# A change to a kernel

A Trainium2 kernel in raw Bass. Each change is traced through the code before it is run; then its result is given, and at the end why.

## The inputs

From the reference program:

~~~python
kernel_name = 'mk_adaln_ffn_d1_seqx_r4_50c2d7'
_drawn_inputs = setup_inputs
def setup_inputs(seed: int=0):
    np.random.seed(seed)
    _w = jnp.asarray
    def _rec_inputs():
        import jax
        import jax.numpy as jnp
        _rk = jax.random.key(seed)
        x = -1.394e-06 + 0.9999 * jax.random.normal(jax.random.fold_in(_rk, 1), (16, 256, 512), jnp.float32)
        _lenS = 256 - jax.random.randint(jax.random.fold_in(_rk, 7), (16,), 0, max(1, 256 // 4) + 1, jnp.int32)
        _lenS2 = 256 - jax.random.randint(jax.random.fold_in(_rk, 8), (16,), 0, max(1, 256 // 4) + 1, jnp.int32)
        cond_2048 = -0.00499425 + 1.0058 * jax.random.normal(jax.random.fold_in(_rk, 11), (16, 512), jnp.float32)
        return (x, cond_2048)
    x, cond_2048 = _rec_inputs()
    def _L0_cond_setup():
        import jax, jax.numpy as jnp
        import numpy as np
        B, T, D = (16, 128, 512)
        key = jax.random.key(seed)
        k0, k1, k2, k3 = jax.random.split(key, 4)
        scale = 1.0 / np.sqrt(D)
        return {'initial_state': jax.random.normal(k0, (B, D), jnp.float32), 'inputs': jax.random.normal(k1, (B, T, D), jnp.float32), 'W_ih': jax.random.normal(k2, (D, 3 * D), jnp.float32) * scale, 'W_hh': jax.random.normal(k3, (D, 3 * D), jnp.float32) * scale, 'b_ih': jnp.zeros((3 * D,), jnp.float32), 'b_hh': jnp.zeros((3 * D,), jnp.float32)}
    _L0_cond_all = _L0_cond_setup()
    _L0_cond_in = {k: v for k, v in _L0_cond_all.items() if k in ('W_ih', 'W_hh', 'b_ih', 'b_hh')}
    del _L0_cond_all
    def _L0_ffn_setup():
        import jax, jax.numpy as jnp
        import numpy as np
        NUM_EXPERTS = 16
        C = 1.0
        key = jax.random.key(seed)
        k1, k2, k3 = jax.random.split(key, 3)
        b, s, h = (4, 512, 512)
        return {'x': jax.random.normal(k1, (b, s, h), dtype=jnp.float32), 'router_w': jax.random.normal(k2, (h, NUM_EXPERTS), dtype=jnp.float32) * 0.02, 'router_b': jnp.zeros((NUM_EXPERTS,), dtype=jnp.float32), 'expert_w': jax.random.normal(k3, (h, h), dtype=jnp.float32) * 0.02, 'expert_b': jnp.zeros((h,), dtype=jnp.float32)}
    _L0_ffn_all = _L0_ffn_setup()
    _L0_ffn_in = {k: v for k, v in _L0_ffn_all.items() if k in ('router_w', 'router_b', 'expert_w', 'expert_b')}
    del _L0_ffn_all
    return {'x': x, 'cond_2048': cond_2048, 'L0_cond_W_ih': _L0_cond_in['W_ih'], 'L0_cond_W_hh': _L0_cond_in['W_hh'], 'L0_cond_b_ih': _L0_cond_in['b_ih'], 'L0_cond_b_hh': _L0_cond_in['b_hh'], 'L0_ffn_router_w': _L0_ffn_in['router_w'], 'L0_ffn_router_b': _L0_ffn_in['router_b'], 'L0_ffn_expert_w': _L0_ffn_in['expert_w'], 'L0_ffn_expert_b': _L0_ffn_in['expert_b']}
def setup_inputs(seed=0):
    import zlib
    import numpy as np
    out = dict(_drawn_inputs(seed))
    spreads = {'L0_cond_b_ih': (0.0, 0.8),
     'L0_cond_b_hh': (0.0, 0.8),
     'L0_ffn_router_b': (0.0, 0.8),
     'L0_ffn_expert_b': (0.0, 0.718)}
    factors = {'cond_2048': 8.0, 'L0_cond_W_hh': 4.561, 'L0_ffn_router_w': 3.627}
    for name, (base, spread) in spreads.items():
        noise = np.random.default_rng([zlib.crc32(name.encode()), seed]).standard_normal(out[name].shape)
        drawn = base * np.exp(spread * noise) if base else spread * noise
        out[name] = jnp.asarray(drawn.astype(out[name].dtype))
    for name, factor in factors.items():
        out[name] = (out[name] * factor).astype(out[name].dtype)
    return out
~~~

## The kernel

This version passes the check below. Parts that the changes do not touch are left out, as marked.

~~~python
import concourse.bass as bass
from concourse import mybir
from contextlib import ExitStack
def gru_expert_choice_kernel(nc, x, cond, w_ih, w_hh, b_ih, b_hh, router_w, router_b, expert_w, expert_b, out):
    F32, F16, BF16, U16 = mybir.dt.float32, mybir.dt.float16, mybir.dt.bfloat16, mybir.dt.uint16
    ALU = mybir.AluOpType
    ACT = mybir.ActivationFunctionType
    AX = mybir.AxisListType
    B, T, D = x.shape
    NE = router_w.shape[1]
    P = 128
    Q = 32
    J = P // Q
    K = D // P
    KH = K // 2
    G = 3
    S = Q // B
    TT = P // B
    NT = T // TT
    NB = T // S
    CAP = (B * T) // NE
    NG = 4
    NI = P // NE
    QUAD = 4
    SEG = B * NG
    HC = KH * Q
    IN, R_, Z_, HN = 0, HC, 2 * HC, 3 * HC
    GC = 4 * HC
    PAIRS = 3
    GROUP = 2 * S
    GROUPS = T // GROUP
    UPPER_ROUNDS, LOWER_ROUNDS = 14 // 2, 16 // 2
# ... lines 33 to 37 left out
    IN_LOOP = 12
# ... lines 39 to 44 left out
    ROUTER_AT = {t: [(t // (QUAD * TT) - 1, kc) for kc in range(K) if (t // (QUAD * TT) - 1, kc) not in LATER]
                 for t in range(QUAD * TT, T, QUAD * TT)}
    ROUTER_AT.update({t: [chunk] for t, chunk in zip([t for t, i in SLOTS_AT.items() if SLOTS[i % len(SLOTS)] == 2], LATER)})
    ROUTER_ORDER = [0, 1, 3, 2, 5, 6, 4, 7]
    TAIL_PAIRS = 2
    PLAIN = IN_LOOP + 2 * TAIL_PAIRS
    TAIL_ORDER = [(0, "P5"), (1, "P5"), (0, "P1"), (1, "P1"), (0, "P2"), (0, "P6"), (1, "P2"), (1, "P6"),
                  (0, "P3"), (0, "P7"), (1, "P3"), (1, "P7"), (0, "P4"), (1, "P4")]
    TAIL_UNITS = 4 * len(TAIL_ORDER)
# ... lines 54 to 64 stand in the diff
    FAR = 8192.0
    SCALE = 2.0 ** 64
    BY_TOKEN = "p (b g t) -> p b g t"
    HALVES = [slice(0, D // 2), slice(D // 2, D)]
    FFN_LOADS = (3 + NI + K) * 16
    X_DMAS = J * S * 16
    x_blocks = x.rearrange("b (n r j) (k i c) -> n i r b (j k) c", j=J, r=S, k=K, i=J)
    x_rows = x.rearrange("b (n t) d -> n b t d", t=TT)
    out_rows = out.rearrange("b (n t) d -> n b t d", t=TT)
    ctx = ExitStack()
    with ctx:
        def sb(name, shape, dt=F32):
            return ctx.enter_context(nc.sbuf_tensor(name, shape, dt))
# ... lines 78 to 84 left out
        wr = sb("wr", [P, 2, K, Q])
# ... lines 86 to 88 left out
        zeros = sb("zeros", [P, SEG])
# ... lines 90 to 93 left out
        xS = sb("xS", [P, 2, 4, KH, 2, Q])
# ... lines 95 to 104 left out
        zT = [sb(f"zT{a}", [P, KH, Q]) for a in range(2)]
        nT = [sb(f"nT{a}", [P, KH, Q]) for a in range(2)]
# ... lines 107 to 114 left out
        ones = tile(NT - 4)[0:1, P:P + Q]
# ... lines 116 to 136 left out
        prefix_ends = columns_of_wih[:, (1 + G) * D + TT - 1:(2 + G) * D:TT]
        prefix_starts = columns_of_wih[:, (1 + G) * D - 1:(2 + G) * D - 1:TT]
        lower = free[7].bitcast(U16)[:, 0:D]
        junk = [free[9].bitcast(U16)[:, 0:D], free[10].bitcast(U16)[:, 0:D], free[11].bitcast(U16)[:, 0:D], free[8].bitcast(U16)[:, 0:D]]
        scores_by_expert = sb("scores_by_expert", [P, D])
        Sc = scores_by_expert[:, :]
        upper_bits = sb("upper_bits", [P, D], U16)
        upper = upper_bits[:, :]
        junk_first = sb("junk_first", [P, 3 * P], U16)
        by_token_scores = sb("by_token_scores", [P, P])
# ... lines 147 to 152 stand in the diff
        thr_upper = sb("thr_upper", [P, 1])
        thr_lower = sb("thr_lower", [P, 1])
        thr = sb("thr", [P, 1])
        target = sb("target", [P, 3])
        cand = sb("cand", [P, 3])
        steps = sb("steps", [P, 2, 6])
        base = sb("base", [P, 3])
        thr_away = sb("thr_away", [P, 1])
        beyond = sb("beyond", [P, 1])
        edge = sb("edge", [P, 1])
        cnt = sb("cnt", [P, 3], F16)
        cnt_beyond = sb("cnt_beyond", [P, 2], F16)
        cnt_first = sb("cnt_first", [P, NG, 3], F16)
        reached = sb("reached", [P, 3])
# ... lines 167 to 175 stand in the diff
        ffn_ps = pb("ffn_ps", [P, D])
# ... lines 177 to 184 stand in the diff
        def routed(*quads):
            return 1 + max(ROUTER_ORDER.index(quad) for quad in quads)
        tail_banks = [gates[2], gates[0]]
        tail_p5 = [left, right]
        def bank(n):
            return ffn_ring[(n - PLAIN - 1) % BANKS]
# ... lines 191 to 260 left out
        soft = sem("soft")
# ... lines 262 to 266 left out
        cnt_all = sem("cnt_all")
# ... lines 268 to 275 left out
        R_ready = sem("R_ready")
        R_summed = sem("R_summed")
# ... lines 278 to 284 left out
        ctx.enter_context(nc.allow_low_precision(reason="whole numbers of at most D, exact in float16"))
        block = ctx.enter_context(nc.Block())
        @block.sync
        def _(sp):
            def load_x(n):
                for i in range(J):
                    for r in range(S):
                        rows = slice(Q * i + B * r, Q * i + B * (r + 1))
                        sp.dma_start(x_in[rows, n % 2, :].rearrange("p (jk c) -> p jk c", c=Q),
# ... lines 294 to 304 left out
            for hi in range(2):
                sp.dma_start(wr[:, hi, :, hi * NE:(hi + 1) * NE],
# ... lines 307 to 324 left out
            rounds = UPPER_ROUNDS + LOWER_ROUNDS
# ... lines 326 to 339 left out
        def _(pool):
            step = 0
            def then_step(ins):
                nonlocal step
                step += 1
                ins.then_inc(masks_step, 1)
                pool.wait_ge(masks_step, step)
            def fill(out_, columns, p):
                return nc.gpsimd.affine_select(out=out_, in_=out_, pattern=[*[[0, c] for c in columns], [-1, NE]],
                                               compare_op=ALU.not_equal, fill=1.0, base=-p, channel_multiplier=1)
            nc.gpsimd.memset(ones, 1.0).then_inc(ones_ready, 1)
            then_step(nc.gpsimd.memset(ident, 0.0))
            nc.gpsimd.affine_select(out=ident, in_=ident, pattern=[[-1, P]], compare_op=ALU.not_equal, fill=1.0, base=0,
                                    channel_multiplier=1).then_inc(ident_ready, 1)
# ... lines 354 to 363 stand in the diff
                    if j + 1 < J:
# ... lines 365 to 370 stand in the diff
                                    fill=0.0, base=NE - 1, channel_multiplier=-1).then_inc(masks_ready, 1)
        @block.scalar
        def _(act):
            act.dma_start(bih[:, 0, :], b_ih.rearrange("(o g c) -> o g c", o=1, g=G)[:, 2]).then_inc(b_loaded, 16)
            act.dma_start(bih[:, 1:, :], b_ih.rearrange("(o g c) -> o g c", o=1, g=G)[:, 0:2]).then_inc(b_loaded, 16)
# ... lines 376 to 383 left out
            def begin_group(g):
                preset_hn(gates[2 * g % PAIRS][1], 1)
                preset_bank(gates[2 * g % PAIRS][0], 0).then_inc(first_preset, 1)
            def copy_p1(g):
                act.wait_ge(p1_done, g)
                first, second = gates[2 * g % PAIRS]
                nc.scalar.activation(second[:, IN:HN], first[:, IN:HN], ACT.Copy).then_inc(p1_copied, 1)
            def copy_p6(g):
                third, fourth = gates[(2 * g + 1) % PAIRS]
# ... lines 393 to 397 left out
                nc.scalar.activation(third[:, IN:HN], gates[2 * g % PAIRS][1][:, IN:HN], ACT.Copy).then_inc(p6_copied, 1)
            def take_p5(g):
                act.wait_ge(p5_done, g)
                nc.scalar.activation(p5[:, :], gates[(2 * g + 1) % PAIRS][1][:, IN:HN], ACT.Copy).then_inc(p5_taken, 1)
            def take_p7(g):
                act.wait_ge(p7_done, g)
                nc.scalar.activation(p7[:, :], gates[(2 * g + 1) % PAIRS][0][:, IN:HN], ACT.Copy).then_inc(p7_taken, 1)
            def tanh_rz(t, a):
                act.wait_ge(gh_done[a], t + 1)
                nc.scalar.activation(th[a][:, :, :].rearrange("p g c -> p (g c)"), gates[t // S % PAIRS][a][:, R_:HN], ACT.Tanh,
# ... lines 408 to 411 left out
            def preset_ffn(n):
                if n == PLAIN + 1:
                    act.wait_ge(shared_taken, TAIL_PAIRS)
                elif IN_LOOP <= n - BANKS < IN_PSUM:
                    act.wait_ge(ffn_stored, n - BANKS - IN_LOOP + 1)
                nc.scalar.activation(bank(n)[:, :], be[:, :], ACT.Copy).then_inc(ffn_preset, 1)
            def store_ffn(n):
                if n < PLAIN:
                    pair, second = (n - IN_LOOP) // 2, (n - IN_LOOP) % 2
                    act.wait_ge(tail_done, max(TAIL_ORDER.index((pair, p)) for p in (("P4", "P7") if second else ("P3", "P2"))) + 1)
                    act.wait_ge(tail_copied, TAIL_COPIES.index((pair, 2)) + 1)
                    source = tail_banks[pair][second]
                else:
                    act.wait_ge(ffn_done, n - PLAIN + 1)
                    source = bank(n)
                act.wait_ge(log_done, routed(n // QUAD))
                nc.scalar.activation(tile(n), source[:, :], ACT.Copy).then_inc(ffn_stored, 1)
# ... lines 429 to 447 left out
            def preset_right(of):
                nc.scalar.activation(right, of, ACT.Copy).then_inc(right_preset, 1)
# ... lines 450 to 491 left out
            for a in range(2):
                nc.scalar.activation(bias[:, a, :], gates[0][a][:, 0:GC], ACT.Copy).then_inc(bias_ready, 1)
            act.wait_ge(bias_ready, 2)
            for a in range(2):
                preset_bank(gates[1][a], a).then_inc(preset[a], 1)
# ... lines 497 to 532 left out
            preset_ffn(PLAIN)
# ... lines 534 to 541 left out
            def count_beyond(half, key):
                act.wait_ge(beyond_ready, half + 1)
                nc.scalar.activation(junk[3], key, ACT.Sign, bias=beyond[:, :],
                                     accum_out=cnt_beyond[:, half:half + 1]).then_inc(cnt_act, 1)
            for r in range(1, UPPER_ROUNDS + LOWER_ROUNDS + 1):
                if r == UPPER_ROUNDS + 1:
                    count_beyond(0, upper)
                    act.wait_ge(key_ready, NG + 1)
                if r == 1:
                    count_first_third(NG - 1)
                else:
                    count_third(r, upper if r <= UPPER_ROUNDS else lower)
# ... lines 554 to 579 stand in the diff
                if OUT_ORDER[i] >= IN_PSUM and OUT_ORDER[i] + BANKS < NT + 1:
                    act.wait_ge(out_ready, i + 1)
                    preset_ffn(OUT_ORDER[i] + BANKS)
                if i % 2:
                    act.wait_ge(out_ready, i + 1)
                    if i < NT - 1:
# ... lines 586 to 589 left out
        def _(pe):
            def by_tile(w, kc, a):
                return w[:, kc, 0:G, a * HC * J:(a + 1) * HC * J].rearrange("p g (k j c) -> p j g k c", j=J, c=Q)
            def project(q, a, kc):
                for j in range(J):
                    mm = nc.tensor.matmul(gates[q][a][Q * j:Q * (j + 1), IN:HN].rearrange("b (g k c) -> b g k c", g=G, k=KH),
                                          xT[:, 0, kc, Q * q:Q * (q + 1)], by_tile(wih, kc, a)[:, j],
                                          start=False, stop=(kc == K - 1), skip_group_check=True)
                return mm
            def product(ps, rows, columns):
                for k in range(KH):
                    for j in range(J):
                        mm = nc.tensor.matmul(ps[Q * j:Q * (j + 1), IN:HN].rearrange("b (g k c) -> b g k c", g=G, k=KH),
                                              rows(k), columns(k, j), start=False, stop=(k == KH - 1), skip_group_check=True)
                return mm
            def part(half, a):
                return lambda k, j: by_tile(wih, half * KH + k, a)[:, j]
            def t3(k, j):
                return wih[:, 0:G, G, k * HC * J:(k + 1) * HC * J].rearrange("p g (k j c) -> p j g k c", j=J, c=Q)[:, j]
            def w_sum(i):
                return lambda k, j: w_sums[:, i, k, :, :].rearrange("p g (k j c) -> p j g k c", j=J, c=Q)[:, j]
            def x_part(g, block, half):
                n, first = g // 2, (g % 2 * 2 + block) * Q
                return lambda k: xT[:, n % 2, half * KH + k, first:first + Q]
            def x_sum(g, i):
                return lambda k: xS[:, g // 2 % 2, i - 1, k, g % 2, :]
            def products(t):
                g, s = t // GROUP + 1, t % GROUP
                if s == 0 and g > 1:
                    pe.wait_ge(p7_added, g - 1)
                    product(gates[(2 * g - 1) % PAIRS][0], x_part(g - 1, 1, 1), w_sum(1))
                if g == GROUPS:
                    return
                first, second = gates[2 * g % PAIRS]
                third, fourth = gates[(2 * g + 1) % PAIRS]
# ... lines 625 to 644 left out
            def recurrent(t, a, kc):
                s = t % S
                rows = B if s == 0 else Q
                if t == 0:
                    columns = h0_t[:, kc * B:(kc + 1) * B]
                else:
                    end = PAD + (t - 1) // TT * D + (kc + 1) * P
                    columns = tok[:, end - rows * TT + (t - 1) % TT:end:TT]
                for j in range(J):
                    mm = nc.tensor.matmul(gates[t // S % PAIRS][a][Q * j:Q * j + rows, R_:GC].rearrange("b (g k c) -> b g k c", g=G, k=KH),
                                          columns, by_tile(whh, kc, a)[:, j],
                                          start=False, stop=(kc == K - 1), skip_group_check=True)
                if kc == K - 1:
                    mm.then_inc(gh_done[a], 1)
# ... lines 659 to 679 left out
            def pair_slot(i):
# ... lines 681 to 706 left out
                for u in range(sum(SLOTS[:at]), sum(SLOTS[:at + 1])):
# ... lines 708 to 710 left out
                    for j in range(J):
                        mm = nc.tensor.matmul((right if p % 2 else left)[Q * j:Q * (j + 1), cols],
                                              rows[:, k * P + Q * j:k * P + Q * (j + 1)], columns[:, k, cols],
                                              start=False, stop=(k == KH - 1), skip_group_check=True)
                mm.then_inc(slot_done, 1)
            def paired(unit):
# ... lines 717 to 723 left out
                if part == 0:
# ... lines 725 to 727 left out
                    elif p == "P1":
# ... lines 729 to 740 left out
                for j in range(J):
                    mm = nc.tensor.matmul(to[Q * j:Q * (j + 1), cols], rows[:, k * P + Q * j:k * P + Q * (j + 1)], columns[:, k, cols],
                                          start=False, stop=(k == KH - 1), skip_group_check=True)
                if part == 3:
                    mm.then_inc(tail_done, 1)
            unit = 0
            def expert(units, widest=1):
                nonlocal unit
                last = min(unit + units, TAIL_UNITS + (NT - 1 - PLAIN) * UNITS)
# ... lines 750 to 752 left out
                while unit < last:
                    n, kc, quarter = PLAIN + (unit - TAIL_UNITS) // UNITS, (unit - TAIL_UNITS) % UNITS // 4, unit % 4
# ... lines 755 to 757 left out
                    if kc == 0 and quarter == 0:
                        pe.wait_ge(ffn_preset, n - PLAIN + 1)
                    for j in range(J):
                        mm = nc.tensor.matmul(bank(n)[Q * j:Q * (j + 1), cols], tile(n)[:, kc * P + Q * j:kc * P + Q * (j + 1)],
                                              we[:, kc, cols], start=False, stop=(kc == K - 1), skip_group_check=True)
                    if kc == K - 1 and quarter + width == 4:
                        mm.then_inc(ffn_done, 1)
            def last_tile():
                n = NT - 1
                for half, cols in enumerate(HALVES):
                    pe.wait_ge(ffn_preset, n + half - PLAIN + 1)
                    for kc in range(K):
                        for j in range(J):
                            mm = nc.tensor.matmul(bank(n + half)[Q * j:Q * (j + 1), cols], tile(n)[:, kc * P + Q * j:kc * P + Q * (j + 1)],
                                                  we[:, kc, cols], start=False, stop=(kc == K - 1), skip_group_check=True)
                    mm.then_inc(last_done, 1)
            def router_last_step():
                for kc in range(K):
                    if kc % KH == 0:
                        pe.wait_ge(h_ready[kc // KH], T)
                    mm = nc.tensor.matmul(log_ps[P - Q:P, NG - 1, TT - 1:P:TT], wr[:, 1, kc, :],
                                          tile(NT - 1)[:, kc * P + TT - 1:(kc + 1) * P:TT],
                                          start=False, stop=(kc == K - 1), skip_group_check=True)
                mm.then_inc(log_done, 1)
            def router(t, quad, kc):
                g, hi = quad // 2, quad % 2
# ... lines 784 to 786 left out
                for j in range(J):
                    known = TT - 1 if quad * QUAD + j == NT - 1 else TT
                    mm = nc.tensor.matmul(log_ps[Q * j:Q * (j + 1), g, :].rearrange("e (b t) -> e b t", b=B)[:, :, 0:known],
                                          wr[:, hi, kc, :],
                                          tile(quad * QUAD + j)[:, kc * P:(kc + 1) * P].rearrange("p (b t) -> p b t", b=B)[:, :, 0:known],
                                          start=False, stop=(kc == K - 1), skip_group_check=True)
                if kc == K - 1 and quad < NT // QUAD - 1:
                    mm.then_inc(log_done, 1)
            def set_bits(ps):
                for j in range(J):
                    mm = nc.tensor.matmul(ps[Q * j:Q * (j + 1), :], zeros16[:, 0:Q], zeros16[:, :], start=True, stop=True,
                                          skip_group_check=True)
                return mm
            pe.wait_ge(zeros16_ready, 1)
            for ps in (ffn_ps, gates[2][0], gates[0][0], gates[0][1], gates[1][0], gates[1][1], gates[2][1],
# ... lines 802 to 805 left out
            for k in range(K):
                mm = nc.tensor.matmul(ffn_ps[:, k * P:(k + 1) * P], x_first[:, k * P:(k + 1) * P], ident,
                                      start=False, stop=True, skip_group_check=True)
            mm.then_inc(x_first_turned, 1)
            pe.wait_ge(h0_loaded, 16)
            for k in range(K):
                mm = nc.tensor.matmul(gates[2][0][:, k * B:(k + 1) * B], h0[:, k * P:(k + 1) * P], ident[0:B, 0:B],
                                      start=False, stop=True, skip_group_check=True)
            mm.then_inc(h0_turned, 1)
            pe.wait_ge(ones_ready, 1)
            pe.wait_ge(b_loaded, 3 * 16)
            for a in range(2):
                for b, first in ((bih, IN), (bhh, R_)):
                    for j in range(J):
                        mm = nc.tensor.matmul(gates[0][a][Q * j:Q * (j + 1), first:first + G * HC]
                                              .rearrange("b (g k c) -> b g k c", g=G, k=KH), ones,
                                              b[:, :, a * HC * J:(a + 1) * HC * J].rearrange("p g (k j c) -> p j g k c", j=J, c=Q)[:, j],
                                              start=False, stop=(b is bhh), skip_group_check=True)
            mm.then_inc(bias_summed, 1)
            pe.wait_ge(xT_ready, K)
            for q in range(2):
                for a in range(2):
                    pe.wait_ge(bias_ready if q == 0 else preset[a], a + 1 if q == 0 else 1)
                for kc in range(K):
                    pe.wait_ge(wih_turned, kc + 1)
                    for a in range(2):
                        mm = project(q, a, kc)
                    if q == 1 and kc == KH - 1:
                        mm.then_inc(plain_used, 1)
            pe.wait_ge(pad_cleared, 1)
            for t in range(T):
# ... lines 837 to 839 left out
                if t == QUAD * TT:
# ... lines 841 to 851 left out
                if t >= T - GROUP:
                    expert(LAST_UNITS[t % GROUP])
            expert(2)
            router_last_step()
            expert(SOFTMAX_UNITS)
            def sum_by_expert(ps, of, mask=same_expert):
                for j in range(J):
                    mm = nc.tensor.matmul(ps[Q * j:Q * (j + 1), :], mask[:, Q * j:Q * (j + 1)], of,
                                          start=True, stop=True, skip_group_check=True)
                return mm
            def sum_counts(r, third):
                pe.wait_ge(cnt_act, third - 1)
                pe.wait_ge(cnt_own, r - 1)
                sum_by_expert(cnt_ps, cnt[:, :]).then_inc(cnt_all, 1)
            def sum_beyond(half, counted):
                expert(BEYOND_UNITS[half][0], widest=4)
                pe.wait_ge(cnt_act, counted - 1)
                sum_by_expert(cnt_beyond_ps[half], cnt_beyond[:, half:half + 1]).then_inc(cnt_all, 1)
                expert(BEYOND_UNITS[half][1], widest=4)
            pe.wait_ge(masks_ready, 1)
            pe.wait_ge(log_taken, NG)
            for g in range(NG):
                pe.wait_ge(first_own, g + 1)
                pe.wait_ge(first_act, g + 1)
                for j in range(J):
                    mm = nc.tensor.matmul(cnt_ps[Q * j:Q * (j + 1), :], same_expert[:, Q * j:Q * (j + 1)], cnt_first[:, g, :],
                                          start=(g == 0), stop=(g == NG - 1), skip_group_check=True)
            mm.then_inc(cnt_all, 1)
            expert(ROUND_UNITS, widest=4)
            for r in range(2, UPPER_ROUNDS):
                sum_counts(r, r)
                expert(ROUND_UNITS, widest=4)
            sum_counts(UPPER_ROUNDS, UPPER_ROUNDS)
            sum_beyond(0, UPPER_ROUNDS + 1)
            for r in range(UPPER_ROUNDS + 1, UPPER_ROUNDS + LOWER_ROUNDS):
                sum_counts(r, r + 1)
                expert(ROUND_UNITS, widest=4)
# ... lines 889 to 896 stand in the diff
                pe.wait_ge(chosen_ready, i + 1)
                for j in range(J):
                    mm = nc.tensor.matmul(weight_ps[Q * j:Q * (j + 1), g * NI:(g + 1) * NI], chosen[:, g * P + Q * j:g * P + Q * (j + 1)],
                                          group_of[:, :], start=True, stop=True, skip_group_check=True)
                mm.then_inc(weight_done, 1)
# ... lines 902 to 904 left out
        def _(dve):
# ... lines 906 to 909 left out
            V.memset(zeros[:, :], 0.0)
            def turn_x(n, k):
                if k == 0:
                    dve.wait_ge(x_loaded[n % 2], (n + 1) // 2 * X_DMAS)
                V.transpose(xT[:, n % 2, k, :].rearrange("p (r j b) -> p j r b", r=S, j=J),
                            x_in[:, n % 2, :].rearrange("p (j k c) -> p k j c", j=J, k=K)[:, k]).then_inc(xT_ready, 1)
            def sum_x(n, i):
# ... lines 917 to 919 left out
                in0, in1, op = {1: (a21, a22, ALU.add), 2: (s1, a11, ALU.subtract), 3: (a11, a21, ALU.subtract),
                                4: (a12, s2, ALU.subtract)}[i]
# ... lines 922 to 926 left out
            def add_p5(g):
                dve.wait_ge(p5_taken, g)
                second = gates[2 * g % PAIRS][1]
                V.tensor_tensor(second[:, IN:HN], second[:, IN:HN], p5[:, :], ALU.add).then_inc(p5_added, 1)
            def add_p7(g):
                dve.wait_ge(p7_taken, g)
                fourth = gates[(2 * g + 1) % PAIRS][1]
                V.tensor_tensor(fourth[:, IN:HN], fourth[:, IN:HN], p7[:, :], ALU.add).then_inc(p7_added, 1)
            dve.wait_ge(x_first_turned, 1)
            for k in range(K):
                V.tensor_copy(xT[:, 0, k, :].rearrange("p (t b) -> p b t", t=TT),
                              ffn_ps[:, k * P:(k + 1) * P].rearrange("p (b t) -> p b t", b=B)).then_inc(xT_ready, 1)
            dve.wait_ge(h0_turned, 1)
            V.tensor_copy(h0_t, gates[2][0][:, 0:K * B]).then_inc(h0_ready, 1)
            dve.wait_ge(h0_ready, 1)
            V.tensor_scalar(half_h[:, :, :], h0_t.rearrange("p (k b) -> p k b", k=K), 0.5, None, ALU.mult).then_inc(half_h_ready, 1)
# ... lines 943 to 947 left out
            b11, b12, b21, b22 = (wih[:, half * KH:(half + 1) * KH, 0:G, a * HC * J:(a + 1) * HC * J]
# ... lines 949 to 951 left out
            V.tensor_tensor(T3, b22, b12, ALU.subtract).then_inc(w_summed, 1)
            dve.wait_ge(w_summed, 1)
            V.tensor_tensor(w_sums[:, 0], T3, b11, ALU.add).then_inc(w_summed, 1)
            dve.wait_ge(w_summed, 2)
            V.tensor_tensor(w_sums[:, 1], b21, w_sums[:, 0], ALU.subtract).then_inc(w_summed, 1)
            dve.wait_ge(plain_used, 1)
            V.tensor_tensor(b12, b12, b11, ALU.subtract).then_inc(w_summed, 1)
# ... lines 959 to 961 left out
            V.tensor_tensor(bias[:, 1, IN:HN], bias[:, 1, IN:HN], bias[:, 0, IN:HN], ALU.subtract).then_inc(bias_turned, 1)
            def step(t):
                s = t % S
                rows = slice(s * B, (s + 1) * B)
                ps = gates[t // S % PAIRS]
                by_chunk = tile(t // TT).rearrange("p (k b t) -> p k b t", k=K, t=TT)[:, :, :, t % TT]
                chunks = [slice(a * KH, (a + 1) * KH) for a in range(2)]
                def take_r(a):
                    dve.wait_ge(th_ready[a], t + 1)
                    V.scalar_tensor_tensor(u[a][:, :], th[a][:, 0, :], 1.0, ps[a][:, HN:GC], ALU.add, ALU.mult).then_inc(u_ready[a], 1)
                def add_in(a):
                    dve.wait_ge(u_ready[a], t + 1)
                    V.scalar_tensor_tensor(v[a][:, :], u[a][:, :], 0.5, ps[a][:, IN:R_], ALU.mult, ALU.add).then_inc(v_ready[a], 1)
                def turn_z(a):
                    V.transpose(zT[a][:, :, :].rearrange("p k q -> p (k q)"), th[a][:, 1, :]).then_inc(zT_ready[a], 1)
                def take_z(a):
                    dve.wait_ge(zT_ready[a], t + 1)
                    dve.wait_ge(half_h_ready, t + 1)
                    V.scalar_tensor_tensor(z_h[a][:, :, :], zT[a][:, :, rows], 1.0, half_h[:, chunks[a], :], ALU.add, ALU.mult)
# ... lines 981 to 983 left out
                def take_n(a):
                    dve.wait_ge(nT_ready[a], t + 1)
                    V.scalar_tensor_tensor(new_n[a][:, :, :], zT[a][:, :, rows], 1.0, nT[a][:, :, rows],
                                           ALU.subtract, ALU.mult).then_inc(new_n_ready[a], 1)
                def new_state(a):
                    dve.wait_ge(new_n_ready[a], t + 1)
                    V.scalar_tensor_tensor(by_chunk[:, chunks[a]], new_n[a][:, :, :], -0.5, z_h[a][:, :, :],
                                           ALU.mult, ALU.add).then_inc(h_ready[a], 1)
# ... lines 992 to 1006 left out
                if t + 1 < T:
                    V.tensor_scalar(half_h[:, :, :], by_chunk, 0.5, None, ALU.mult).then_inc(half_h_ready, 1)
            def sum_we(i):
                b11, b12, b21, b22 = we[:, KH:K, 0:D // 2], we[:, KH:K, D // 2:D], we[:, 0:KH, 0:D // 2], we[:, 0:KH, D // 2:D]
                t1, t2, t3, t4 = (we_sums[:, c, :, :] for c in range(4))
                if i == 0:
                    dve.wait_ge(ffn_w_loaded, FFN_LOADS)
                    V.tensor_tensor(be_more, be[:, D // 2:D], be[:, 0:D // 2], ALU.subtract).then_inc(be_ready, 1)
# ... lines 1015 to 1017 left out
                V.tensor_tensor(out_, in0, in1, ALU.subtract).then_inc(we_summed, 1)
            def sum_tok(pair, i):
# ... lines 1020 to 1026 left out
                out_, in0, in1, op = [(s1, a21, a22, ALU.add), (s2, s1, a11, ALU.subtract), (s3, a11, a21, ALU.subtract),
                                      (s4, a12, s2, ALU.subtract)][i]
                V.tensor_tensor(out_, in0, in1, op).then_inc(tok_summed, 1)
            def sum_tail(pair, i):
# ... lines 1031 to 1037 left out
                out_, in0, in1, op = [(s3, a11, a21, ALU.subtract), (a21, a21, a22, ALU.add), (s2, a21, a11, ALU.subtract),
                                      (s4, a12, s2, ALU.subtract)][i]
                V.tensor_tensor(out_, in0, in1, op).then_inc(tail_summed, 1)
            def add_half(out_, in0, half, done, taken):
                dve.wait_ge(slot_done, done)
                dve.wait_ge(half_taken, taken)
                V.tensor_tensor(out_, in0, half, ALU.add).then_inc(half_added, 1)
# ... lines 1045 to 1054 left out
            def mark(ins):
                nonlocal chain
                chain += 1
                ins.then_inc(soft, 1)
                return chain
            def link(ins):
                mark(ins)
                dve.wait_ge(soft, chain)
            def soften(g, i):
                cols = slice(g * P, (g + 1) * P)
                def by_row(of):
                    return of[:, :].unsqueeze(2).broadcast_to([P, P // NE, NE])
                if chain:
                    dve.wait_ge(soft, chain)
# ... lines 1069 to 1071 left out
                if i == 1:
                    dve.wait_ge(log_taken, g + 1)
                    mark(V.tensor_reduce(row[:, :], scores, AX.X, ALU.max))
                if i == 2:
                    V.tensor_tensor(scores, scores, by_row(row), ALU.subtract).then_inc(shifted, 1)
                if i == 3:
                    dve.wait_ge(soft_exp, g + 1)
                    mark(V.tensor_reduce(row[:, :], scores, AX.X, ALU.add))
                if i == 4:
                    mark(V.reciprocal(row_inv[:, :], row[:, :]))
                if i == 5:
                    mark(V.tensor_tensor(scores, scores, by_row(row_inv), ALU.mult))
                if i == 6:
                    link(V.transpose(Sc[:, cols], by_token_scores[:, :]))
                    V.tensor_copy(upper[:, cols], S_halves[:, cols, 1]).then_inc(key_ready, 1)
            def count_first(g, c):
# ... lines 1088 to 1090 left out
                count = V.tensor_scalar(junk_first[:, (c + 1) * P:(c + 2) * P], upper[:, cols], cand[:, c:c + 1], None, ALU.is_ge,
                                        ALU.add, accum_out=cnt_first[:, g, c:c + 1])
# ... lines 1093 to 1100 left out
                    V.memset(steps[:, 0, 3 + c:4 + c], (unit, unit, -unit)[c])
                    last = V.memset(cand[:, c:c + 1], (unit, 2 * unit, 0.5 - 3 * unit)[c])
                last.then_inc(cand_ready, 1)
            V.memset(target[:, 0:2], float(CAP))
            V.memset(target[:, 2:3], float(2 * CAP - B * T))
            start_search(thr_upper, UPPER_ROUNDS)
# ... lines 1107 to 1113 stand in the diff
                if n + 1 < NT and 0 <= at < 2:
                    turn_x(n + 1, 2 * at)
                    turn_x(n + 1, 2 * at + 1)
                if n + 1 < NT and n == 0 and 2 <= at < 4:
                    sum_x(n + 1, 2 * at - 3)
                    sum_x(n + 1, 2 * at - 2)
# ... lines 1120 to 1126 left out
                if TT + 4 <= t < TT + 8:
                    sum_we(t - TT - 4)
# ... lines 1129 to 1133 left out
                if 2 * TT <= t < 2 * TT + 4:
                    sum_tok(0, t - 2 * TT)
# ... lines 1136 to 1149 left out
            def count(key):
                for c in range(2):
                    last = V.tensor_scalar(junk[c], key, cand[:, c:c + 1], None, ALU.is_ge, ALU.add,
                                           accum_out=cnt[:, c:c + 1])
                last.then_inc(cnt_own, 1)
            def prepare(thr_part, new, moved):
                V.tensor_scalar(thr_away[:, :], thr_part[:, :], -1.0, 0.5, ALU.mult, ALU.add).then_inc(thr_turned, 1)
                V.tensor_scalar(steps[:, 1 - new, :], steps[:, new, :], 0.25, None, ALU.mult)
                V.scalar_tensor_tensor(base[:, 0:2], steps[:, new, 0:2], 0.25, thr_part[:, :].broadcast_to([P, 2]),
                                       ALU.mult, ALU.add)
                dve.wait_ge(thr_turned, moved + 1)
                V.scalar_tensor_tensor(base[:, 2:3], steps[:, new, 2:3], 0.25, thr_away[:, :], ALU.mult, ALU.add)
            def reach(r, moved):
                dve.wait_ge(cnt_all, r)
                V.scalar_tensor_tensor(reached[:, :], cnt_ps[:, 0:3], 1.0, target[:, :], ALU.mult, ALU.is_ge,
                                       accum_out=n_reached[:, :]).then_inc(reached_ready, 1)
                dve.wait_ge(reached_ready, moved + 1)
            def move(out_, thr_part, last_steps):
                V.scalar_tensor_tensor(out_, steps[:, last_steps, 3:4], n_reached[:, :], thr_part[:, :],
                                       ALU.mult, ALU.add).then_inc(thr_moved, 1)
            def refine(r, moved, thr_part, key, new, turned):
                reach(r, moved)
                V.scalar_tensor_tensor(cand[:, :], steps[:, 1 - new, 3:6], n_reached[:, :],
                                       base[:, :], ALU.mult, ALU.add).then_inc(cand_ready, 1)
                move(thr_part[:, :], thr_part, 1 - new)
                dve.wait_ge(cand_ready, moved + 2)
                count(key)
# ... lines 1177 to 1183 stand in the diff
                V.scalar_tensor_tensor(beyond[:, :], steps[:, last_steps, 5:6], n_reached[:, :], beyond[:, :],
                                       ALU.mult, ALU.add).then_inc(beyond_ready, 1)
            def start_beyond(turned):
                dve.wait_ge(thr_turned, turned)
                link(V.tensor_scalar(beyond[:, :], thr_away[:, :], -1.0, None, ALU.add))
            start_beyond(UPPER_ROUNDS)
            reach(UPPER_ROUNDS, UPPER_ROUNDS - 1)
            move(thr_upper[:, :], thr_upper, 0)
            move_beyond(0)
            dve.wait_ge(thr_moved, UPPER_ROUNDS)
            V.scalar_tensor_tensor(lower, upper, thr_upper[:, :], S_halves[:, :, 0], ALU.is_equal, ALU.mult)\
                .then_inc(key_ready, 1)
            V.tensor_copy(thr[:, :].bitcast(U16)[:, 1:2], thr_upper[:, :])
# ... lines 1197 to 1203 stand in the diff
            N = float(B * T)
            dve.wait_ge(cnt_all, UPPER_ROUNDS + 1)
            above_half = cnt_beyond_ps[0]
            V.tensor_scalar(target[:, 0:2], above_half.broadcast_to([P, 2]), -0.5, CAP - 0.5 * N, ALU.mult, ALU.add)
            V.tensor_scalar(target[:, 2:3], above_half, -1.0, 2 * CAP - 2 * N, ALU.mult, ALU.add)
            target_set = mark(V.tensor_scalar(need_base[:, :], above_half, -0.5, CAP - N, ALU.mult, ALU.add))
# ... lines 1210 to 1216 stand in the diff
            refine(ALL_ROUNDS, ALL_ROUNDS - 2, thr_lower, lower, 1, ALL_ROUNDS - 1)
            start_beyond(ALL_ROUNDS)
            reach(ALL_ROUNDS + 1, ALL_ROUNDS - 1)
            move(thr[:, :].bitcast(U16)[:, 0:1], thr_lower, 1)
            move_beyond(1)
            dve.wait_ge(thr_moved, ALL_ROUNDS)
            V.tensor_scalar(edge[:, :], thr[:, :], -SCALE, None, ALU.mult).then_inc(edge_ready, 1)
# ... lines 1224 to 1230 stand in the diff
            mark(V.tensor_scalar(need[:, :], cnt_beyond_ps[1], -0.5, need_base[:, :], ALU.mult, ALU.add))
            for p in range(4):
                dve.wait_ge(xs_loaded[p], 8 * 16)
            dve.wait_ge(half_taken, IN_LOOP // 2 * 4)
# ... lines 1235 to 1243 stand in the diff
            fits_set = {}
            def compare(g):
                fits_set[g] = mark(V.tensor_tensor(fits[:, :, g], ranks[:, :, g],
                                                   fit_by_token[:, :, g].unsqueeze(2).broadcast_to([P, B, TT]), ALU.is_le))
            def choose(g):
                dve.wait_ge(soft, fits_set[g])
                cols = slice(g * P, (g + 1) * P)
                V.tensor_tensor(chosen[:, cols].rearrange("p (b t) -> p b t", b=B),
                                Sc[:, cols].rearrange("p (b t) -> p b t", b=B), fits[:, :, g],
                                ALU.mult).then_inc(chosen_ready, 1)
            def take_weights(places):
                dve.wait_ge(weight_done, places.stop)
                g = min(QUARTERS[places])
                link(V.tensor_copy(weight[:, g:g + 2, :], weight_ps.rearrange("p (g i) -> p g i", g=NG)[:, g:g + 2, :]))
# ... lines 1258 to 1260 left out
            def merge(n):
                half = xs_tile(n)[:, D // 2:D]
                dve.wait_ge(shared_taken, TAIL_PAIRS)
                V.scalar_tensor_tensor(half, shared[:, (n - IN_LOOP) // 2, :], weight_of(n), half, ALU.mult, ALU.add).then_inc(merged, 1)
            def add_x(i):
                n = OUT_ORDER[i]
                if i + 1 < NT and IN_LOOP <= OUT_ORDER[i + 1] < PLAIN:
                    merge(OUT_ORDER[i + 1])
                if IN_LOOP <= n < PLAIN:
                    dve.wait_ge(merged, n - IN_LOOP + 1)
                if IN_LOOP <= n < IN_PSUM:
                    dve.wait_ge(ffn_stored, n - IN_LOOP + 1)
                elif n >= IN_PSUM:
                    dve.wait_ge(ffn_done, n - PLAIN + 1)
                V.scalar_tensor_tensor(result(n), result(n) if n < IN_PSUM else bank(n)[:, :], weight_of(n),
                                       xs_tile(n),
                                       ALU.mult, ALU.add).then_inc(out_ready, 1)
# ... lines 1278 to 1291 left out
            for half, cols in enumerate(HALVES):
                dve.wait_ge(last_done, half + 1)
                V.scalar_tensor_tensor(xs_tile(NT - 1)[:, cols], bank(NT - 1 + half)[:, cols], weight[:, NG - 1, NI - 1:NI],
                                       xs_tile(NT - 1)[:, cols], ALU.mult, ALU.add).then_inc(out_ready, 1)
# ... lines 1296 to 1313 left out
~~~

## The check

Each version is built for the chip and then run in the instruction-level simulator with its race detector on. The run must end, and the outputs must be finite and agree with the reference within bounds. A version can fail by a data race, a semaphore race, a deadlock, NaN or inf, wrong values, a read of memory that it has not written, or a refusal by the build. The simulator fills memory that was never written with NaN and refuses most reads of bytes that still belong to an earlier tile.

## Change 1, to the kernel above

~~~diff
--- before.py
+++ after.py
@@ -54,11 +54,11 @@
     TAIL_COPIES = [(0, 0), (1, 0), (0, 1), (1, 1), (0, 2), (1, 2)]
     TAIL_SUMS_AT = [190, 191, 198, 199, 214, 215, 222, 223]
     BANKS = 6
-    LAST_UNITS, SOFTMAX_UNITS, ROUND_UNITS = [3, 6, 4, 5], 17, 9
-    BEYOND_UNITS, TIE_UNITS = [[7, 5], [8, 6]], [8, 6]
+    LAST_UNITS, SOFTMAX_UNITS, ROUND_UNITS = [3, 6, 4, 5], 17, 10
+    BEYOND_UNITS, TIE_UNITS = [[7, 5], [8, 2]], [6, 6]
     EVACUATED = 9
     IN_PSUM = IN_LOOP + EVACUATED
-    PSUM_PLACES = [0, 1, 2, 4, 9, 14, 19, 23, 28, 30, 31]
+    PSUM_PLACES = [0, 1, 2, 3, 7, 12, 17, 22, 27, 30, 31]
     stored_tiles, psum_tiles = iter(range(IN_PSUM)), iter(range(IN_PSUM, NT))
     OUT_ORDER = [next(psum_tiles if i in PSUM_PLACES else stored_tiles) for i in range(NT)]
     QUARTERS = [2, 3, 0, 1]
@@ -147,6 +147,7 @@
         scores = by_token_scores[:, :].rearrange("p (n e) -> p n e", e=NE)
         same_expert = sb("same_expert", [P, P], F16)
         before = sb("before", [P, P], F16)
+        behind = sb("behind", [P, P], F16)
         group_of = sb("group_of", [P, NI])
         row = sb("row", [P, P // NE])
         row_inv = sb("row_inv", [P, P // NE])
@@ -167,9 +168,8 @@
         n_reached = sb("n_reached", [P, 1])
         need_base = sb("need_base", [P, 1])
         need = sb("need", [P, 1])
-        R = sb("R", [P, SEG], F16)
-        others = sb("others", [P, 1 + SEG])
-        scan_b = sb("scan_b", [P, SEG])
+        R_padded = sb("R_padded", [P, 1 + SEG], F16)
+        R, R_earlier = R_padded[:, 1:], R_padded[:, 0:SEG]
         fit = sb("fit", [P, SEG])
         weight = sb("weight", [P, NG, NI])
         gates = [[pb(f"gates{pair}{a}", [P, D]) for a in range(2)] for pair in range(PAIRS)]
@@ -177,8 +177,7 @@
         log_ps = pb("log_ps", [P, NG, P])
         ffn_ring = [ffn_ps, gates[2][0], gates[2][1], gates[0][0], gates[0][1], gates[1][0]]
         cnt_ps = log_ps[:, 0, 0:3]
-        R_total_ps = gates[1][1][:, 0:SEG]
-        R_before_ps = gates[1][1][:, SEG:2 * SEG]
+        ties_ps = gates[1][1][:, 0:SEG]
         weight_ps = gates[1][1][:, 2 * SEG:2 * SEG + NG * NI]
         cnt_beyond_ps = [gates[1][1][:, 2 * SEG + NG * NI:2 * SEG + NG * NI + 1], log_ps[:, 0, 3:4]]
         left, right = ffn_ps[:, 0:D // 2], ffn_ps[:, D // 2:D]
@@ -354,10 +353,12 @@
             nc.gpsimd.memset(tok[:, 0:PAD], 0.0).then_inc(pad_cleared, 1)
             then_step(nc.gpsimd.memset(same_expert[:, :], 0.0))
             then_step(nc.gpsimd.memset(before[:, :], 0.0))
+            then_step(nc.gpsimd.memset(behind[:, :], 0.0))
             then_step(nc.gpsimd.memset(group_of[:, :], 1.0))
             for i in range(NI):
                 then_step(fill(same_expert[:, :], [NI], NE * i))
             by_group = before[:, :].rearrange("p (j h e) -> p j h e", j=J, h=2)
+            by_group_behind = behind[:, :].rearrange("p (j h e) -> p j h e", j=J, h=2)
             for j in range(J):
                 for hi in range(2):
                     p = Q * j + NE * hi
@@ -365,6 +366,10 @@
                         then_step(fill(by_group[:, j + 1:, hi, :], [J - 1 - j], p))
                     if hi == 0:
                         then_step(fill(by_group[:, :, 1, :], [J], p))
+                    if j:
+                        then_step(fill(by_group_behind[:, 0:j, hi, :], [j], p))
+                    if hi == 1:
+                        then_step(fill(by_group_behind[:, :, 0, :], [J], p))
             then_step(nc.gpsimd.affine_select(out=group_of[:, :], in_=group_of[:, :], pattern=[[-NE, NI]],
                                               compare_op=ALU.is_ge, fill=0.0, base=0, channel_multiplier=1))
             nc.gpsimd.affine_select(out=group_of[:, :], in_=group_of[:, :], pattern=[[NE, NI]], compare_op=ALU.is_ge,
@@ -554,26 +559,26 @@
                 if r <= TAIL_PAIRS:
                     copy_tail(r - 1, 2)
                     take_p5_of(r - 1)
-                elif r % 2 and r <= 11:
+                elif r % 2 and r <= 9:
                     preset_ffn(PLAIN + r // 2)
                 elif r <= 10:
                     store_ffn(IN_LOOP + r // 2 - 2)
+                    if r == 10:
+                        preset_ffn(PLAIN + BANKS - 1)
+                elif r == 11:
+                    store_ffn(PLAIN)
                 elif r == 12:
-                    store_ffn(PLAIN)
                     preset_ffn(PLAIN + BANKS)
+                    store_ffn(PLAIN + 1)
                 elif r == 13:
-                    store_ffn(PLAIN + 1)
-                elif r == 14:
                     preset_ffn(PLAIN + BANKS + 1)
                 else:
-                    store_ffn(PLAIN + 2)
-                    preset_ffn(PLAIN + BANKS + 2)
+                    store_ffn(PLAIN + r - 12)
+                    preset_ffn(PLAIN + BANKS + r - 12)
+            count_beyond(1, lower)
             act.wait_ge(edge_ready, 1)
             nc.scalar.activation(side.rearrange(BY_TOKEN, b=B, g=NG), Sc.rearrange("p (g b t) -> p b g t", g=NG, b=B), ACT.Sign,
                                  bias=edge[:, :], scale=SCALE).then_inc(side_ready, 1)
-            count_beyond(1, lower)
-            store_ffn(IN_PSUM - 2)
-            preset_ffn(IN_PSUM + BANKS - 2)
             store_ffn(IN_PSUM - 1)
             preset_ffn(IN_PSUM + BANKS - 1)
             for i in range(NT):
@@ -889,8 +894,11 @@
             sum_counts(UPPER_ROUNDS + LOWER_ROUNDS, UPPER_ROUNDS + LOWER_ROUNDS + 1)
             sum_beyond(1, UPPER_ROUNDS + LOWER_ROUNDS + 2)
             pe.wait_ge(R_ready, 1)
-            sum_by_expert(R_total_ps, R[:, :])
-            sum_by_expert(R_before_ps, R[:, :], before).then_inc(R_summed, 1)
+            for j in range(J):
+                for mask, of in ((behind, R_earlier), (before, R)):
+                    mm = nc.tensor.matmul(ties_ps[Q * j:Q * (j + 1), :], mask[:, Q * j:Q * (j + 1)], of,
+                                          start=(mask is behind), stop=(mask is before), skip_group_check=True)
+            mm.then_inc(R_summed, 1)
             for i, g in enumerate(QUARTERS):
                 if i % 2 == 0:
                     expert(TIE_UNITS[i // 2], widest=4)
@@ -1107,7 +1115,7 @@
             for t in range(T):
                 n, tt = t // TT, t % TT
                 step(t)
-                if t == 2 * TT:
+                if t == 3 * TT - 2:
                     dve.wait_ge(ffn_w_loaded, FFN_LOADS)
                     V.tensor_scalar(log_ps[:, :, :], log_ps[:, :, :], br[:, 0:1], None, ALU.add).then_inc(log_biased, 1)
                 at = tt - 2 if n == 0 else tt
@@ -1177,7 +1185,7 @@
                 dve.wait_ge(thr_moved, moved + 1)
                 prepare(thr_part, new, turned)
             prepare(thr_upper, 0, 0)
-            with dve.Fori(0, (UPPER_ROUNDS - 1) // 2) as q:
+            for q in range((UPPER_ROUNDS - 1) // 2):
                 refine(q * 2 + 1, q * 2, thr_upper, upper, 1, q * 2 + 1)
                 refine(q * 2 + 2, q * 2 + 1, thr_upper, upper, 0, q * 2 + 2)
             def move_beyond(last_steps):
@@ -1197,7 +1205,7 @@
             dve.wait_ge(beyond_ready, 1)
             start_search(thr_lower, LOWER_ROUNDS)
             V.memset(no_prefix, 0.0)
-            V.memset(others[:, 0:1], 0.0)
+            V.memset(R_padded[:, 0:1], 0.0)
             dve.wait_ge(cand_ready, UPPER_ROUNDS + 1)
             dve.wait_ge(key_ready, NG + 1)
             count(lower)
@@ -1210,7 +1218,7 @@
             prepare(thr_lower, 0, UPPER_ROUNDS)
             dve.wait_ge(soft, target_set)
             LOW = UPPER_ROUNDS + 2
-            with dve.Fori(0, (LOWER_ROUNDS - 1) // 2) as q:
+            for q in range((LOWER_ROUNDS - 1) // 2):
                 refine(q * 2 + LOW, q * 2 + UPPER_ROUNDS, thr_lower, lower, 1, q * 2 + UPPER_ROUNDS + 1)
                 refine(q * 2 + LOW + 1, q * 2 + UPPER_ROUNDS + 1, thr_lower, lower, 0, q * 2 + UPPER_ROUNDS + 2)
             ALL_ROUNDS = UPPER_ROUNDS + LOWER_ROUNDS
@@ -1224,7 +1232,7 @@
             S_by_token = Sc.rearrange("p (g b t) -> p b g t", g=NG, b=B)
             link(V.tensor_scalar(tie.rearrange(BY_TOKEN, b=B, g=NG), S_by_token, thr[:, :], None, ALU.is_equal))
             link(V.tensor_tensor_scan(prefix, tie, zeros16[:, :], 0.0, ALU.add, ALU.add))
-            V.tensor_tensor(R[:, :], prefix_ends, prefix_starts, ALU.subtract).then_inc(R_ready, 1)
+            V.tensor_tensor(R, prefix_ends, prefix_starts, ALU.subtract).then_inc(R_ready, 1)
             dve.wait_ge(side_ready, 1)
             mark(V.scalar_tensor_tensor(rank, side, -FAR, prefix, ALU.mult, ALU.add))
             dve.wait_ge(cnt_all, ALL_ROUNDS + 2)
@@ -1235,9 +1243,7 @@
             dve.wait_ge(half_added, IN_LOOP // 2 * 3)
             dve.wait_ge(R_ready, 1)
             dve.wait_ge(R_summed, 1)
-            link(V.tensor_tensor(others[:, 1:], R_total_ps, R[:, :], ALU.subtract))
-            link(V.tensor_tensor_scan(scan_b[:, :], zeros[:, :], others[:, 0:SEG], need[:, 0:1], ALU.add, ALU.subtract))
-            link(V.tensor_tensor(fit[:, :], scan_b[:, :], R_before_ps, ALU.subtract))
+            link(V.tensor_tensor_scan(fit[:, :], zeros[:, :], ties_ps, need[:, 0:1], ALU.add, ALU.subtract))
             fits = prefix.rearrange(BY_TOKEN, b=B, g=NG)
             ranks = rank.rearrange(BY_TOKEN, b=B, g=NG)
             fit_by_token = fit[:, :].rearrange("p (b g) -> p b g", b=B)
~~~

### Trace

**Step 1. The hunks in order.**
- Constants: `ROUND_UNITS` 9→10, `BEYOND_UNITS`, `TIE_UNITS` and `PSUM_PLACES`. They affect the PE unit schedule and `OUT_ORDER`.
- New SBUF mask `behind`, [128,128] F16.
- `R`, `others` and `scan_b` become `R_padded` [128,65] F16, with views `R` (columns 1..64) and `R_earlier` (0..63).
- `R_total_ps` and `R_before_ps` become `ties_ps`, columns 0..63 of bank `gates[1][1]`.
- Pool: memset and fills of `behind`, through `masks_step`.
- ACT: store and preset order in rounds 9 to 15; `count_beyond(1, lower)` moves ahead of the `edge_ready` wait.
- PE: two accumulating matmuls per quadrant into `ties_ps`.
- DVE: bias of `log_ps` at t=22 instead of 16; two `dve.Fori` become `range`; memset of `R_padded[:, 0:1]`; `R` written through the view; three linked instructions become one scan into `fit`.

**Step 2. Sizes.** B=16, T=256, D=512, P=128, Q=32, J=4, K=4, TT=8, NT=32, NG=4, NI=8, SEG=64, PLAIN=16, IN_PSUM=21. Per partition, SBUF gains 256 + 130 bytes and loses 128 + 260 + 256 (before any padding), so it shrinks. `PSUM_PLACES` has 11 entries, and tiles 21..31 are 11, so the iterators in `OUT_ORDER` come out even.

**Step 3. Is `behind` the complement of `before`?** `before` sends (j,hi) to j'>j with the same hi, and hi=0 to every j with hi=1. `behind` sends (j,hi) to j'<j with the same hi, and hi=1 to every j with hi=0. At j=0 nothing is filled by `if j:`; at j=3, `0:3` with count 3 matches the pattern. Together the two cover every group but the source's own. Each fill goes through `then_step`, which waits, and the last Pool instruction raises `masks_ready`, for which PE waits.

**Step 4. Is the arithmetic the same?** The old fit at s was need minus the other groups over s'<s, minus the earlier groups at s. The new scan subtracts, up to s, `before`·R[s'] + `behind`·R[s'-1]. For s'<s both masks contribute, and at s only `before` does. With column 0 of `R_padded` zero the two agree.

**Step 5. PSUM accumulation.** For each j the order is `behind` with `start=True`, then `before` with `start=False`, both in quadrant j and the same 64 columns. The first clears that bank × quadrant's bits and overwrites; the second adds. No other group is open there: `cnt_beyond_ps[0]` was a completed single matmul, and `weight_ps` matmuls come later with their own start. `gates[1][1]` is not in `ffn_ring`. The F16 view `R` starts at byte 2, a legal element alignment.

**Step 6. Who writes `R_padded` column 0 before PE reads it?** `V.memset(R_padded[:, 0:1], 0.0)` precedes the `R` write on the same DVE queue, whose `then_inc(R_ready, 1)` PE awaits. The same form appears in `count`, where only the last of two writes increments `cnt_own`. VectorE being strict FIFO, and the many waited DVE instructions between, close this.

**Step 7. ACT presets and stores.** r=3,5,7,9 preset 17..20; r=10 stores 15 and presets 21; r=11 stores 16; r=12 presets 22, for which `ffn_stored` must reach 16-12+1=5, and stores 12..16 are five. r=12 then stores 17; r=13 presets 23 (needs 6). r=14 stores 18 and presets 24; r=15 stores 19 and presets 25; afterwards store 20, preset 26. Presets stay in ascending order, so `ffn_preset` keeps its meaning. Bank reuse: 18 follows store 12 on `gates[2][0]`, and 21 follows store 15 on `gates[0][1]`.

**Step 8. PE units against that.** `UNITS` and a first call, of 3 units, are in left-out lines; with 16 per tile (K times four quarters), units total 3+18+2+17=40, then 50, 100 after r=6, 112 after the first beyond, 142 after r=10, 182 after r=14, 192, 198, 204. Tile 16 ends at 72, tile 20 at 136. Tile 21 starts at 136 in r=10, where preset 21 follows ACT's own count; tile 22 starts at 152 in r=12; tile 23 at 168 in r=13; tile 24 at 184 in the second beyond. ACT issues each round's count before its blocking work, so PE can get there. No cycle shows; the order of `add_x` against `choose` is in left-out lines.

**Step 9. `count_beyond(1)` earlier.** It waits for `beyond_ready` 2, from `move_beyond(1)`, which precedes `edge_ready` on DVE. `cnt_act` reaches 14 + 2 = 16, the number `sum_beyond` awaits.

**Step 10. `Fori` unrolled and bias moved.** Both ranges are 3 trips; the first waits use 1 and 2, the last 5 and 6, plain integers as before. The bias at t=22 still precedes the router's first t=32; PE's own wait is in left-out lines.

**Step 11. The scan's operands.** The new line is `link(V.tensor_tensor_scan(fit[:, :], zeros[:, :], ties_ps, need[:, 0:1], ALU.add, ALU.subtract))`. One PSUM tensor input and one pointer scalar are legal. Is `need` complete when it is read? It is written by `mark(V.tensor_scalar(need[:, :], ...))`. `mark` increments `soft` but does not wait; only `link` waits.

Between the two stand waits only: `xs_loaded`, `half_taken`, `half_added`, `R_ready`, `R_summed`. In the old code the first instruction there was `link(V.tensor_tensor(others[:, 1:], ...))`, whose wait on `soft` at the whole chain covered `need` before `scan_b` read it. That link is removed with the block.

**Step 12. Does a remaining wait cover it through another engine?** `R_ready` is raised by the `R` write, before `need`. `R_summed` comes from PE, which waited for `R_ready` and earlier counts, never for `soft`. `half_added` 18 comes from earlier DVE work, and `half_taken` 24 counts the in-loop pairs' halves. `xs_loaded` is loads; SP's lines are left out, but nothing printed ties them to `need`. So nothing printed orders the write with the read.

**Step 13. Does the same queue suffice?** The Trainium skill's VectorE page says that the pipeline drain does not make a same-engine read-after-write safe, and that a [P,1] statistic used as the next op's per-partition scalar is read stale without a semaphore or an intervening op. Here the scan is the very next DVE instruction after the write of `need`. The waits may delay the scan in practice, yet they order nothing. Elsewhere the code waits for just this kind of dependency: `target_set`, `reached_ready`, `thr_turned`.

**Step 14. Afterwards.** The scan's own `link` covers `rank` and `fit` for `compare`, so no second hazard follows.

**Step 15. Weighing.** Masks, sums, PSUM bits and preset order hold up. The removed `link` leaves the read of `need` unordered on every schedule, so the forecast is a data race on `need`, reported at the scan; wrong values would be only a consequence.

Verdict before the run: it fails with a data race (chance of passing: 6 in 100).

### Result

The version failed with a data race.

~~~text
RaceCondition: Single-core race (core 0)
READ(need) without proper synchronization with prior op WRITE(need) which is DVE instruction #4502, but this READ is only synchronized with DVE instructions through #4500.
Prior Instruction I-27257 : DVE TensorScalarPtr wait:S[cnt_all]>=17 out=[dt.float32@need_set:[[1, 128], [1, 1]]] in=[dt.float32@log_ps_set+3:[[512, 128], [1, 1]], -0.5, dt.float32@need_base_set:[[1, 128], [1, 1]]] op0=AluOpType.mult reverse0=False op1=AluOpType.add reverse1=False apply_transpose=False is_tensor_scalar_addr=False is_scalar_tensor_tensor=False is_tensor_tensor_scan=False negate_second_output=False  update:S[soft]++1
Current Instruction I-27266 : DVE TensorScalarPtr wait:S[R_summed]>=1 out=[dt.float32@fit_set:[[64, 128], [1, 64]]] in=[dt.float32@zeros_set:[[64, 128], [1, 64]], dt.float32@need_set:[[1, 128], [1, 1]], dt.float32@gates11_set:[[512, 128], [1, 64]]] op0=AluOpType.add reverse0=False op1=AluOpType.subtract reverse1=False apply_transpose=False is_tensor_scalar_addr=False is_scalar_tensor_tensor=True is_tensor_tensor_scan=True negate_second_output=False  update:S[soft]++1
~~~

## Trying a fix

Step 11 found it: I-27257 writes `need` as #4502, and I-27266, the scan into `fit`, is ordered only through #4500, the `R` write behind `R_ready`. The repair must wait for that `soft` increment; `link` at the writer does. No other printed line shows the slip.

~~~diff
--- before.py
+++ after.py
@@ -1237,5 +1237,5 @@
             mark(V.scalar_tensor_tensor(rank, side, -FAR, prefix, ALU.mult, ALU.add))
             dve.wait_ge(cnt_all, ALL_ROUNDS + 2)
-            mark(V.tensor_scalar(need[:, :], cnt_beyond_ps[1], -0.5, need_base[:, :], ALU.mult, ALU.add))
+            link(V.tensor_scalar(need[:, :], cnt_beyond_ps[1], -0.5, need_base[:, :], ALU.mult, ALU.add))
             for p in range(4):
                 dve.wait_ge(xs_loaded[p], 8 * 16)
~~~

`link` raises `soft` once, as `mark` did, so every later chain number stays. The wait then counts the writes of `rank` and `need`, both earlier on the DVE queue, so it cannot deadlock and the scan reads a finished scalar. No space is added. What remains is a fault that the race hid: the order of `add_x`, `choose` and the last expert units rests on left-out lines. A pass is likely. Chance of passing: 88 in 100.

The patched version passed the check.

The run confirms that the awaited write of `need` ends the race, and the check finds no second fault behind it; the patched version was not run on a chip. The patch cures the fault: `link` waits on DVE's own `soft` marks, with no further DVE instruction before the scan, so it gives up no overlap of DVE work and no part of the change. The forecast's doubt about `add_x` and `choose` rested on left-out lines.

## Why change 1 failed

The Trainium skill's VectorE page gives the deciding rule: queue order does not make a same-engine read-after-write safe. Before the change, the deleted `link` on `others` supplied the wait.

On a chip the hazard is real: that page measured a [P,1] scalar read stale by the next op. Here PE's work before `R_summed` may delay the scan long enough; nothing guarantees it, and it was not run.

The trace in hindsight. Steps 11 to 13 decided it, and the message confirms them.

Three side statements are false. Step 1 says "store and preset order in rounds 9 to 15"; round 9 presets tile 20 before and after, so the changes begin at round 10. Step 10 says of both ranges "the first waits use 1 and 2, the last 5 and 6"; that holds for the upper loop, while the lower loop uses 9 and 10 up to 13 and 14. Its "plain integers as before" is false too: the body of `with dve.Fori(...) as q` was written out once for all trips, so `q` was a loop value there and became a plain integer only with `range`.

Step 8 rested on a guessed `UNITS` of 16; steps 10 and 12 touched left-out PE and SP lines. The patched version keeps the masks, accumulation and preset order and passes, so those doubts close as far as the check reaches.

To carry over. When a change deletes an instruction whose helper also waited on a running semaphore, list at least the earlier unwaited writes that this wait covered, and check that a remaining wait or an explicit drain covers each one before a later instruction, on the same queue or another engine, reads it; where none does, add one.
